# A change to a kernel

A Trainium2 kernel in raw Bass. Each change is traced through the code before it is run; then its result is given, and at the end why.

## The inputs

From the reference program:

~~~python
kernel_name = 'mk_macaron_d2_jaxref_r8_7416b0'
~~~

The reference program's inputs, by name, type and shape:

~~~text
L0_attn_x: float32 [4, 1024, 128]
L0_attn_Wq: float32 [128, 128]
L0_attn_bq: float32 [128]
L0_attn_Wk: float32 [128, 128]
L0_attn_bk: float32 [128]
L0_attn_Wv: float32 [128, 128]
L0_attn_bv: float32 [128]
L0_attn_Wo: float32 [128, 128]
L0_attn_bo: float32 [128]
L0_attn_projection: float32 [16, 32, 8]
L0_ffn_expert_sel: float32 [32, 128]
L0_ffn_keys: float32 [32, 128, 64]
L0_ffn_values: float32 [32, 64, 128]
L1_attn_P_q: float32 [16, 128, 64]
L1_attn_P_k: float32 [16, 128, 64]
L1_attn_P_v: float32 [16, 128, 64]
L1_attn_P_o: float32 [16, 128, 64]
L1_ffn_Wg: float32 [128, 8]
L1_ffn_W1: float32 [8, 128, 512]
L1_ffn_b1: float32 [8, 512]
L1_ffn_W2: float32 [8, 512, 128]
L1_ffn_b2: float32 [8, 128]
~~~

## The kernel

This version passes the check below. Parts that the changes do not touch are left out, as marked.

~~~python
from contextlib import ExitStack
import concourse.bass as bass
from concourse import mybir
F32 = mybir.dt.float32
F32R = mybir.dt.float32r
BF16 = mybir.dt.bfloat16
I32 = mybir.dt.int32
U32 = mybir.dt.uint32
ALU = mybir.AluOpType
ACT = mybir.ActivationFunctionType
AX = mybir.AxisListType
P = 128
BATCH, SEQ = 4, 1024
T = BATCH * SEQ
NT = T // P
BT = 4
BLK = BT * P
# ... lines 18 to 22 left out
NCH = H0 * FEAT0 // P
# ... lines 24 to 30 left out
H1, DK = 16, 64
NF2 = H1 * DK // P
QT = SEQ // P
LOGIT_SCALE = 8.0
# ... lines 35 to 40 left out
def build(nc, I, out):
    top = ExitStack()
    def sb(name, shape, dt, stack=top):
        return stack.enter_context(nc.sbuf_tensor(name, shape, dt))
    held = []
    def sem(name):
        held.append(nc.alloc_semaphore(name))
        return held[-1]
    def end_phase():
        nc.clear_and_free_semaphores(list(held))
        nc.all_engine_barrier()
        held.clear()
    x = sb("x", [P, NT, P], F32)
    xh = sb("xh", [P, T], F32R)
    xl = sb("xl", [P, T], F32R)
# ... lines 56 to 61 stand in the diff
    pick = sb("pick", [2 * LO_ROW, PICK], F32R)
    gate = sb("gate", [P, NT, 32], F32)
    ident = sb("ident", [P, P], F32)
    identb = sb("identb", [P, P], BF16)
    before = sb("before", [P, P], BF16)
    onesb = sb("onesb", [P, P], BF16)
    cmask = sb("cmask", [P, P], BF16)
# ... lines 69 to 73 left out
    st = sb("st", [P, BT, 6], F32)
    mv = sb("mv", [P, BT, 2], F32)
    var = sb("var", [P, BT], F32)
    rs = sb("rs", [P, BT], F32)
    rt = sb("rt", [P, BT], F32)
    ed = sb("ed", [P, 2, BT, P], F32)
    xn = ed[:, 0]
# ... lines 81 to 87 stand in the diff
    def tiles(k):
        return psum[:, k, :].rearrange("p (t d) -> p t d", t=BT)
    def blk(i, n=BLK):
        return bass.ds(i * n, n)
    x_in = I["L0_attn_x"].rearrange("b s d -> (b s) d").rearrange("(t p) d -> p t d", p=P)
    out_v = out.rearrange("b s d -> (b s) d").rearrange("(t p) d -> p t d", p=P)
    spare_v, spare_p = sb("spare_v", [P, 1], F32), sb("spare_p", [P, 1], F32)
    def apart(e, spare):
        e.tensor_tensor(spare[:], spare[:], spare[:], ALU.mult)
    LN_STEPS = 15
    def ln_step(e, i, k, step, xn_ready):
        if k > 0:
            e.wait_ge(step, (LN_STEPS - 1) * i + k)
        if k == 0:
            apart(e, spare_v)
# ... lines 103 to 151 left out
    setup_mem.close()
    aT = sb("aT", [P, BLK], F32, scope)
    vT = sb("vT", [P, BLK], F32, scope)
    sq = sb("sq", [P, BLK], F32, scope)
    nrm = sb("nrm", [P, BLK], F32, scope)
    an = sb("an", [P, BLK], F32, scope)
    feat = sb("feat", [P, NCH, BLK], F32, scope)
    den = sb("den", [P, BT, H0], F32, scope)
    o0 = sb("o0", [P, BT, P], F32, scope)
    o0T = sb("o0T", [P, BLK], F32, scope)
    scope.close()
    m_up = sb("m_up", [P, 2, NF1 * P], F32R)
    m_dn = sb("m_dn", [P, 2, NF1 * P], F32R)
# ... lines 165 to 170 stand in the diff
        consts, fixed, cast, wsplit = sem("consts"), sem("fixed"), sem("cast"), sem("wsplit")
        tr_done, tr_out, a_hi, selT_lo = sem("tr_done"), sem("tr_out"), sem("a_hi"), sem("selT_lo")
        step, xn_ready, xT_done, xh_done, xl_done = (sem("s_" + s) for s in (
            "step", "xn_ready", "xT_done", "xh_done", "xl_done"))
        zeroed, b2_zero = sem("zeroed"), sem("b2_zero")
        NLOAD = 17
        with nc.Block() as block:
            @block.sync
            def _(sp):
                for i in range(2):
                    sp.dma_start(x[:, blk(i, NT // 2), :], x_in[:, blk(i, NT // 2), :]).then_inc(x_load, 16)
                sp.dma_start(rawS[:], I["L0_ffn_expert_sel"]).then_inc(w_load, 16)
                sp.dma_start(rawU[:], I["L0_ffn_keys"].rearrange("e d f -> d e f")).then_inc(w_load, 16)
                sp.dma_start(rawD[:], I["L0_ffn_values"].rearrange("(j e) f d -> (e f) j d", e=2)).then_inc(w_load, 16)
                sp.dma_start(rawG[:], I["L1_ffn_Wg"]).then_inc(w_load, 16)
                sp.dma_start(rawB1[:], I["L1_ffn_b1"].rearrange("e (q p) -> (e q) p", p=P)).then_inc(w_load, 16)
                sp.wait_ge(b2_zero, 1)
                for k in range(2):
                    sp.dma_start(rawB2[LO_ROW * k:LO_ROW * k + E1, :], I["L1_ffn_b2"]).then_inc(w_load, 16)
                sp.dma_start(rawP[:], I["L0_attn_projection"].rearrange("(c h) f d -> (h f) c d", c=NCH)).then_inc(w_load, 16)
                for k, n in enumerate("qkv"):
                    sp.dma_start(rawA[:, k, :], I["L0_attn_W" + n]).then_inc(w_load, 16)
                    sp.dma_start(bcol[:, k:k + 1], I["L0_attn_b" + n].rearrange("(p a) -> p a", a=1)).then_inc(w_load, 16)
                sp.dma_start(wo0[:], I["L0_attn_Wo"]).then_inc(w_load, 16)
                sp.dma_start(borow[:], I["L0_attn_bo"].rearrange("(a p) -> a p", a=1)).then_inc(w_load, 16)
                sp.dma_start(gate[:, 0, 0:1], I["L0_attn_bo"].rearrange("(p a) -> p a", a=1)).then_inc(w_load, 16)
            @block.gpsimd
            def _(pool):
# ... lines 199 to 210 left out
                pool.tensor_copy(identb[:], ident[:]).then_inc(consts, 1)
# ... lines 212 to 246 left out
                for hi, lo, w in ((f_uph, f_upl, rawU[:].rearrange("p e f -> p (e f)")),
# ... lines 248 to 253 left out
                    pool.tensor_tensor(lo, w, hi.bitcast(F32), ALU.subtract).then_inc(wsplit, 1)
                pool.memset(gT[:].bitcast(F32), 0.0).then_inc(wsplit, 1)
            @block.tensor
            def _(pe):
                pe.wait_ge(w_load, 16 * NLOAD)
                pe.wait_ge(consts, 7)
                pe.transpose(bank(2)[:, 0:E0], rawS[:], ident[0:E0, 0:E0]).then_inc(tr_done, 1)
                pe.transpose(bank(3)[:, 0:NF1], rawB1[:], ident[0:NF1, 0:NF1]).then_inc(tr_done, 1)
# ... lines 262 to 271 left out
            def _(act):
                act.wait_ge(tr_done, 3)
                act.wait_ge(zeroed, 3)
                act.activation(selw[:, 0], bank(2)[:, 0:E0], ACT.Copy).then_inc(a_hi, 1)
                act.activation(wgw[:, 0], rawG[:], ACT.Copy).then_inc(a_hi, 1)
                act.activation(b1c[:], bank(3)[:, 0:NF1], ACT.Copy).then_inc(tr_out, 1)
                act.activation(pbd[:], bank(4), ACT.Copy).then_inc(tr_out, 1)
                with act.Fori(0, NB) as i:
                    act.wait_ge(xT_done, i + 1)
                    act.activation(xh[:, blk(i)], bank(0), ACT.Copy).then_inc(xh_done, 1)
            @block.vector
            def _(dve):
# ... lines 284 to 288 left out
                with dve.Fori(0, NB) as i:
# ... lines 290 to 292 left out
                    dve.tensor_tensor(xl[:, blk(i)], bank(0), xh[:, blk(i)].bitcast(F32),
                                      ALU.subtract).then_inc(xl_done, 1)
                dve.wait_ge(a_hi, 2)
                dve.tensor_tensor(selw[:, 1], bank(2)[:, 0:E0], selw[:, 0].bitcast(F32),
                                  ALU.subtract).then_inc(selT_lo, 1)
# ... lines 298 to 301 left out
    def product3(pe, dst, wh, wl, i, start=True, stop=True):
# ... lines 303 to 305 left out
    def route_ffn(ph, load_moe):
        names = ("logit_done", "gate_e", "gate_t", "g_in", "max_done", "idx_done", "eq_done", "val_done",
                 "gate_set", "gT_ps", "gT_hi", "gT_lo")
        S = {n: sem(f"{ph}_{n}") for n in names}
        gE = r[:, 0, :]
        eq = hg[:].rearrange("p a b -> p (a b)")[:, 0:BT * TOP0 * E0].rearrange("p (t k e) -> p t k e", t=BT, k=TOP0)
        with nc.Block() as block:
            @block.tensor
            def _(pe):
                with pe.Fori(0, NB) as i:
                    product3(pe, bank(0), routers[:, 0], routers[:, 1], i).then_inc(S["logit_done"], 1)
                    pe.wait_ge(S["gate_e"], i + 1)
                    for t in range(BT):
                        last = pe.transpose(tiles(1)[:, t, :], gE[:, t * P:(t + 1) * P], ident[:])
                    last.then_inc(S["gate_t"], 1)
                    pe.wait_ge(S["gate_set"], i + 1)
                    for t in range(BT):
                        last = pe.transpose(bank(2)[0:E0, t * P:(t + 1) * P], gsel[:, t, :], ident[:])
                    last.then_inc(S["gT_ps"], 1)
            @block.scalar
            def _(act):
                with act.Fori(0, NB) as i:
                    act.wait_ge(S["logit_done"], i + 1)
                    act.activation(gE, bank(0), ACT.Sigmoid).then_inc(S["gate_e"], 1)
                    act.wait_ge(S["gT_ps"], i + 1)
                    act.activation(gT[0:E0, blk(i)], bank(2)[0:E0, :], ACT.Copy).then_inc(S["gT_hi"], 1)
            @block.vector
            def _(dve):
# ... lines 334 to 359 left out
            if load_moe:
                m_load, m_cast, m_split = sem("m_load"), sem("m_cast"), sem("m_split")
                @block.sync
                def _(sp):
                    with sp.Fori(0, E1) as e:
                        sp.wait_ge(m_split, 2 * e)
                        sp.dma_start(ed[:, 0].rearrange("p t d -> p (t d)"),
                                     I["L1_ffn_W1"].rearrange("e d f -> d e f")[:, bass.ds(e, 1), :]
                                     .rearrange("d a f -> d (a f)")).then_inc(m_load, 16)
                        sp.dma_start(ed[:, 1],
                                     I["L1_ffn_W2"].rearrange("e (q p) d -> p (e q) d", p=P)[:, blk(e, BT), :]
                                     ).then_inc(m_load, 16)
                @block.gpsimd
                def _(pool):
                    with pool.Fori(0, E1) as e:
                        pool.wait_ge(m_load, 32 * e + 32)
                        for k, w in enumerate((m_up, m_dn)):
                            raw_w = ed[:, k].rearrange("p t d -> p (t d)")
                            apart(pool, spare_p)
                            pool.tensor_copy(w[:, 0, blk(e)], raw_w).then_inc(m_cast, 1)
                            pool.wait_ge(m_cast, 2 * e + k + 1)
                            pool.tensor_tensor(w[:, 1, blk(e)], raw_w, w[:, 0, blk(e)].bitcast(F32),
                                               ALU.subtract).then_inc(m_split, 1)
    def gated(ph, nf, up, dn, per_gate, func, bias, b2, scale, final):
        names = ("up_done", "g_done", "act_done", "hg_done", "hi_done", "lo_done", "dn_done", "oT_ready",
                 "back_done", "added", "xn_ready", "xT_done", "xh_done", "xl_done", "step", "stored")
        S = {n: sem(f"{ph}_{n}") for n in names}
        B_UP, B_G, B_OUT, B_BACK, B_XT = (0, 1), (2, 3), 4, 5, 6
# ... lines 388 to 396 left out
        def col(w, j):
            return w[:, j * P:(j + 1) * P]
        def picker(j):
            if per_gate > 1:
                at = j // per_gate * P
            else:
                at = 2 * j * P + 64 if 2 * j < E1 else E1 * P + (2 * j - E1) * 64
            return pick[:, at:at + P]
        with nc.Block() as block:
            @block.tensor
            def _(pe):
# ... lines 408 to 432 left out
                def back(i, first):
# ... lines 434 to 467 left out
            def _(act):
# ... lines 469 to 475 left out
                def high(i, j, first):
                    n = i * nf + j
                    act.wait_ge(S["hg_done"], n + 1)
                    if not first or j >= SLOTS:
                        act.wait_ge(S["dn_done"], n - SLOTS + 1)
                    act.activation(hh[:, j % SLOTS, :], hg[:, j % 2, :], ACT.Copy).then_inc(S["hi_done"], 1)
# ... lines 482 to 509 left out
            def _(dve):
# ... lines 511 to 554 left out
            def _(pool):
                def low(i, j, first):
                    n = i * nf + j
                    pool.wait_ge(S["hi_done"], n + 1)
                    if not first or j >= SLOTS:
                        pool.wait_ge(S["dn_done"], n - SLOTS + 1)
                    pool.tensor_tensor(hl[:, j % SLOTS, :], hg[:, j % 2, :], hh[:, j % SLOTS, :].bitcast(F32),
                                       ALU.subtract).then_inc(S["lo_done"], 1)
                for j in range(nf):
                    low(0, j, True)
                with pool.Fori(1, NB) as i:
                    for j in range(nf):
                        low(i, j, False)
            if final:
                @block.sync
                def _(sp):
                    for i in range(NB):
                        sp.wait_ge(S["added"], i + 1)
                        sp.dma_start(out_v[:, blk(i, BT), :], x[:, blk(i, BT), :]).then_inc(S["stored"], 16)
                    sp.wait_ge(S["stored"], 16 * NB)
    def linear_kv():
        names = ("k_done", "v_done", "aT_ready", "sq_ready", "vT_ready", "n_done", "root", "eps", "inv", "an_ready",
                 "vt_done", "v_ready", "f_done", "f_ready", "kv_done", "kv_read")
        S = {n: sem(f"a0_{n}") for n in names}
        B_K, B_V, B_N, B_VT, B_F, B_KV = 0, 1, 2, 3, (4, 5), 6
        kv = bank(B_KV)[:, 0:NCH * (KVW + 1)].rearrange("p (c w) -> p c w", c=NCH)
        UNROLL = SEQ // BLK
        with nc.Block() as block:
            @block.tensor
            def _(pe):
# ... lines 585 to 616 left out
            def _(act):
                with act.Fori(0, NB) as i:
                    act.wait_ge(S["k_done"], i + 1)
                    act.wait_ge(S["an_ready"], i)
                    act.activation(aT[:], bank(B_K), ACT.Identity, bias=bcol[:, 1:2]).then_inc(S["aT_ready"], 1)
                    act.activation(sq[:], bank(B_K), ACT.Square, bias=bcol[:, 1:2]).then_inc(S["sq_ready"], 1)
                    act.wait_ge(S["v_done"], i + 1)
                    act.wait_ge(S["vt_done"], i)
                    act.activation(vT[:], bank(B_V), ACT.Identity, bias=bcol[:, 2:3]).then_inc(S["vT_ready"], 1)
                    act.wait_ge(S["n_done"], i + 1)
                    act.activation(nrm[:], bank(B_N), ACT.Sqrt).then_inc(S["root"], 1)
            @block.vector
            def _(dve):
# ... lines 630 to 653 left out
    def linear_q():
# ... lines 655 to 657 left out
        S = {n: sem(f"a0q_{n}") for n in names}
        B_Q, B_N, B_F, B_OT, B_Y, B_XT, B_QKV = 0, 0, (4, 5), 3, 1, 2, (6, 7)
        UNROLL = SEQ // BLK
        W = KVW + HPC
        with nc.Block() as block:
            @block.tensor
            def _(pe):
                with pe.Fori(0, BATCH) as b:
                    for u in range(UNROLL):
                        i = b * UNROLL + u
                        pe.wait_ge(S["root"], i)
                        product3(pe, bank(B_Q), w0[:, 0, 0], w0[:, 1, 0], i).then_inc(S["q_done"], 1)
# ... lines 670 to 672 left out
                        for c in range(NCH):
# ... lines 674 to 676 left out
                            pe.matmul(bank(B_F[c % 2]), pbd[:, c * P:(c + 1) * P], an[:], start=True,
                                      stop=True).then_inc(S["f_done"], 1)
                        pe.wait_ge(S["f_ready"], i * NCH + NCH)
                        pe.wait_ge(S["o_ready"], i)
                        for t in range(BT):
                            for c in range(NCH):
                                at = (t % 2 * NCH + c) * W
# ... lines 684 to 695 left out
                        last.then_inc(S["y_done"], 1)
# ... lines 697 to 702 left out
            def _(act):
                with act.Fori(0, NB) as i:
                    act.wait_ge(S["q_done"], i + 1)
                    act.wait_ge(S["an_ready"], i)
                    act.activation(aT[:], bank(B_Q), ACT.Identity, bias=bcol[:, 0:1]).then_inc(S["aT_ready"], 1)
                    act.activation(sq[:], bank(B_Q), ACT.Square, bias=bcol[:, 0:1]).then_inc(S["sq_ready"], 1)
# ... lines 709 to 711 left out
                    act.activation(o0T[:], bank(B_OT), ACT.Copy).then_inc(S["oT_ready"], 1)
                    act.wait_ge(S["xT_done"], i + 1)
                    act.activation(xh[:, blk(i)], bank(B_XT), ACT.Copy).then_inc(S["xh_done"], 1)
            @block.vector
            def _(dve):
                with dve.Fori(0, NB) as i:
                    dve.wait_ge(S["root"], i + 1)
                    dve.tensor_scalar(nrm[:], nrm[:], NORM_EPS, None, ALU.add).then_inc(S["eps"], 1)
                    dve.wait_ge(S["eps"], i + 1)
                    dve.reciprocal(nrm[:], nrm[:]).then_inc(S["inv"], 1)
                    dve.wait_ge(S["inv"], i + 1)
                    dve.tensor_tensor(an[:], aT[:], nrm[:], ALU.mult).then_inc(S["an_ready"], 1)
                    for c in range(NCH):
                        dve.wait_ge(S["f_done"], i * NCH + c + 1)
                        dve.tensor_scalar(feat[:, c, :], bank(B_F[c % 2]), 0.0, YAT_EPS, ALU.max,
                                          ALU.add).then_inc(S["f_ready"], 1)
# ... lines 728 to 734 left out
                    dve.reciprocal(den[:], den[:]).then_inc(S["den_inv"], 1)
# ... lines 736 to 744 left out
                    dve.wait_ge(S["y_done"], i + 1)
                    xb = x[:, blk(i, BT), :]
                    dve.tensor_tensor(xb, xb, tiles(B_Y), ALU.add).then_inc(S["added"], 1)
# ... lines 748 to 750 left out
                    dve.tensor_tensor(xl[:, blk(i)], bank(B_XT), xh[:, blk(i)].bitcast(F32),
                                      ALU.subtract).then_inc(S["xl_done"], 1)
    def turn_gates(ph, n_exp):
        names = ("g_ready", "g_turned", "g_hi", "g_lo")
        S = {n: sem(f"{ph}_{n}") for n in names}
        with nc.Block() as block:
            @block.vector
            def _(dve):
                with dve.Fori(0, NB) as i:
                    dve.wait_ge(S["g_turned"], i)
                    dve.tensor_copy(gsel[:, :, 0:n_exp], gate[:, blk(i, BT), 0:n_exp]).then_inc(S["g_ready"], 1)
                    dve.wait_ge(S["g_hi"], i + 1)
                    dve.tensor_tensor(gT[LO_ROW:LO_ROW + n_exp, blk(i)], bank(0)[0:n_exp, :],
                                      gT[0:n_exp, blk(i)].bitcast(F32), ALU.subtract).then_inc(S["g_lo"], 1)
            @block.tensor
            def _(pe):
                with pe.Fori(0, NB) as i:
                    pe.wait_ge(S["g_ready"], i + 1)
                    pe.wait_ge(S["g_lo"], i)
                    for t in range(BT):
                        last = pe.transpose(bank(0)[0:n_exp, t * P:(t + 1) * P], gsel[:, t, 0:n_exp], ident[:])
                    last.then_inc(S["g_turned"], 1)
            @block.scalar
            def _(act):
                with act.Fori(0, NB) as i:
                    act.wait_ge(S["g_turned"], i + 1)
                    act.activation(gT[0:n_exp, blk(i)], bank(0)[0:n_exp, :], ACT.Copy).then_inc(S["g_hi"], 1)
    def route_moe(ph, load_vo):
        names = ("logit_done", "lg_ready", "lg_turned", "lg_in", "exp_done", "step", "m_ready", "counted")
        S = {n: sem(f"{ph}_{n}") for n in names}
        lgE = r[:, 0, :]
        N = NT * E1
        space = [hg[:, a, k * N:(k + 1) * N].rearrange("p (t e) -> p t e", t=NT) for a in range(2) for k in range(2)]
        L, G, A, M1 = space
# ... lines 785 to 793 stand in the diff
                with pe.Fori(0, NB) as i:
                    product3(pe, bank(0), routers[:, 0], routers[:, 1], i).then_inc(S["logit_done"], 1)
                    pe.wait_ge(S["lg_in"], i)
                    pe.wait_ge(S["lg_ready"], i + 1)
# ... lines 798 to 803 stand in the diff
                pe.matmul(bank(3), onesb[:], m16[:].rearrange("p t e -> p (t e)"), start=True,
# ... lines 805 to 813 stand in the diff
                with act.Fori(0, NB) as i:
                    act.wait_ge(S["logit_done"], i + 1)
                    act.wait_ge(S["lg_turned"], i)
# ... lines 817 to 822 stand in the diff
                        act.activation(o_h[:, k * BLK:(k + 1) * BLK], bank(4 + k), ACT.Copy).then_inc(o_hi, 1)
            @block.vector
            def _(dve):
                with dve.Fori(0, NB) as i:
                    dve.wait_ge(S["lg_turned"], i + 1)
                    dve.tensor_copy(L[:, blk(i, BT), :], tiles(1)[:, :, E0:E0 + E1]).then_inc(S["lg_in"], 1)
                dve.wait_ge(S["lg_in"], NB)
                n = 0
                def then(ins):
                    nonlocal n
# ... lines 833 to 835 left out
                def wide(v):
                    return v.unsqueeze(2).to_broadcast([P, NT, E1])
# ... lines 838 to 847 left out
                dve.wait_ge(S["exp_done"], 1)
# ... lines 849 to 871 left out
                then(dve.tensor_tensor(pos[:, :, E1:], pos[:, :, E1:],
                                       tot[:, NT - 1:NT, 0:E1].to_broadcast([P, NT, E1]), ALU.add))
                then(dve.tensor_scalar(pos, pos, float(CAP), None, ALU.is_lt))
                then(dve.tensor_tensor(A, M1, pos[:, :, 0:E1], ALU.mult))
                then(dve.tensor_tensor(B2, M2, pos[:, :, E1:], ALU.mult))
                then(dve.tensor_tensor(B2, A, B2, ALU.add))
                then(dve.tensor_tensor(A, M1, M2, ALU.add))
                then(dve.tensor_tensor(A, A, G, ALU.mult))
                then(dve.tensor_reduce(s1, A, AX.X, ALU.add))
                then(dve.tensor_scalar(s1, s1, GATE_EPS, None, ALU.add))
                then(dve.reciprocal(s2, s1))
                then(dve.tensor_tensor(G, G, B2, ALU.mult))
                then(dve.tensor_tensor(gate[:, :, 0:E1], G, wide(s2), ALU.mult))
                if load_vo:
                    for k in range(2):
                        dve.wait_ge(o_hi, k + 1)
# ... lines 888 to 1040 stand in the diff
                    for b in range(PER):
                        unit(h * PER + b, b, False, False)
                for b in range(PER):
# ... lines 1044 to 1087 stand in the diff
                    for b in range(PER):
# ... lines 1089 to 1103 stand in the diff
    setup()
    end_phase()
    route_ffn("r0", False)
    end_phase()
    gated("f0", final=False, **ffn)
    end_phase()
    linear_kv()
# ... lines 1111 to 1156 left out
~~~

## The check

Each version is built for the chip and then run in the instruction-level simulator with its race detector on. The run must end, and the outputs must be finite and agree with the reference within bounds. A version can fail by a data race, a semaphore race, a deadlock, NaN or inf, wrong values, a read of memory that it has not written, or a refusal by the build. The simulator fills memory that was never written with NaN and refuses most reads of bytes that still belong to an earlier tile.

## Change 1, to the kernel above

~~~diff
--- before.py
+++ after.py
@@ -56,6 +56,9 @@
     wreg = sb("wreg", [P, 4, 2048], F32R)
     r = sb("r", [P, 2, BLK], F32)
     hg = sb("hg", [P, 2, BLK], F32)
+    raw_mem = ExitStack()
+    raw_q, raw_k, raw_v, raw_o = (sb("raw_" + n, [P, H1 * DK], F32, raw_mem) for n in "qkvo")
+    raw_mem.close()
     hh = sb("hh", [P, SLOTS, BLK], F32R)
     hl = sb("hl", [P, SLOTS, BLK], F32R)
     gT = sb("gT", [2 * LO_ROW, T], F32R)
@@ -81,7 +84,7 @@
     oT = ed[:, 1].rearrange("p t d -> p (t d)")
     gtok = r[:, 1, 0:BT * E0].rearrange("p (t e) -> p t e", t=BT)
     gsel = r[:, 1, BT * E0:2 * BT * E0].rearrange("p (t e) -> p t e", t=BT)
-    raw = sb("raw", [P, 2, DK], F32)
+    hw = sb("hw", [P, 2, P], F32R)
     psum = top.enter_context(nc.psum_tensor("psum", [P, 8, BLK], F32))
     def bank(k):
         return psum[:, k, :]
@@ -165,6 +168,9 @@
     f_uph, f_upl = wreg[:, 0, :], wreg[:, 1, :]
     f_dnh, f_dnl = wreg[:, 2, :], wreg[:, 3, :]
     NV = H1 * DK
+    f_h, f_l = (wreg[:, k, :].rearrange("p (h d) -> p h d", h=H1) for k in (2, 3))
+    qkT = ed[0:DK, 0].rearrange("p t d -> p (t d)").rearrange("p (k d) -> p k d", k=4)
+    form = [ed[:, 1, 2 * k:2 * k + 2, :].rearrange("p t d -> p (t d)") for k in range(2)]
     v_h, v_l, o_h, o_l = (wreg[:, k // 2, (k % 2) * NV:(k % 2 + 1) * NV] for k in range(4))
     def setup():
         x_load, w_load = sem("x_load"), sem("w_load")
@@ -785,9 +791,11 @@
         B2, M2 = (r[:, 1, k * N:(k + 1) * N].rearrange("p (t e) -> p t e", t=NT) for k in range(2))
         small = st16[:]
         if load_vo:
-            v_load, o_load0, o_load1, v_cast, v_split, o_turned, o_hi, o_lo = (sem("vo_" + s) for s in (
-                "v_load", "o_load0", "o_load1", "v_cast", "v_split", "o_turned", "o_hi", "o_lo"))
-            o_load = (o_load0, o_load1)
+            v_load, o_load, v_cast, o_turned, o_hi, o_lo = (sem("vo_" + s) for s in (
+                "v_load", "o_load", "v_cast", "o_turned", "o_hi", "o_lo"))
+            qk_load, qk_turned, qkT_ready, f_done, f_out, f_hi, f_lo = (sem("qk_" + s) for s in (
+                "load", "turned", "ready", "f_done", "f_out", "f_hi", "f_lo"))
+            PAIRS = H1 // 2
         with nc.Block() as block:
             @block.tensor
             def _(pe):
@@ -798,6 +806,19 @@
                     for t in range(BT):
                         last = pe.transpose(tiles(1)[:, t, :], lgE[:, t * P:(t + 1) * P], ident[:])
                     last.then_inc(S["lg_turned"], 1)
+                if load_vo:
+                    pe.wait_ge(qk_load, 32)
+                    for g in range(PAIRS):
+                        for a in range(2):
+                            for k, w in enumerate((raw_q, raw_k)):
+                                last = pe.transpose(bank(6)[0:DK, (2 * a + k) * P:(2 * a + k + 1) * P],
+                                                    w[:, (2 * g + a) * DK:(2 * g + a + 1) * DK], ident[:])
+                        last.then_inc(qk_turned, 1)
+                        pe.wait_ge(qkT_ready, g + 1)
+                        for a in range(2):
+                            last = pe.matmul(bank(7)[:, a * P:(a + 1) * P], qkT[:, 2 * a, :], qkT[:, 2 * a + 1, :],
+                                             start=True, stop=True)
+                        last.then_inc(f_done, 1)
                 pe.wait_ge(S["m_ready"], 1)
                 pe.matmul(bank(2), before[:], m16[:].rearrange("p t e -> p (t e)"), start=True,
                           stop=True).then_inc(S["counted"], 1)
@@ -805,9 +826,10 @@
                           stop=True).then_inc(S["counted"], 1)
                 if load_vo:
                     for k in range(2):
-                        pe.wait_ge(o_load[k], 16)
+                        pe.wait_ge(o_load, 16)
                         for q in range(BT):
-                            last = pe.transpose(tiles(4 + k)[:, q, :], ed[:, k, q, :], ident[:])
+                            last = pe.transpose(tiles(4 + k)[:, q, :], raw_o[:, (k * BT + q) * P:(k * BT + q + 1) * P],
+                                                ident[:])
                         last.then_inc(o_turned, 1)
             @block.scalar
             def _(act):
@@ -817,6 +839,20 @@
                     act.activation(lgE, bank(0), ACT.Copy).then_inc(S["lg_ready"], 1)
                 act.wait_ge(S["step"], 2)
                 act.activation(G, A, ACT.Exp).then_inc(S["exp_done"], 1)
+                if load_vo:
+                    def forms(g, slot, first):
+                        act.wait_ge(qk_turned, g + 1)
+                        act.activation(qkT, bank(6)[0:DK, :].rearrange("p (k d) -> p k d", k=4), ACT.Copy
+                                       ).then_inc(qkT_ready, 1)
+                        act.wait_ge(f_done, g + 1)
+                        if not first:
+                            act.wait_ge(f_lo, g - 1)
+                        act.activation(form[slot], bank(7)[:, 0:2 * P], ACT.Copy, scale=LOGIT_SCALE).then_inc(f_out, 1)
+                    for g in range(2):
+                        forms(g, g, True)
+                    with act.Fori(1, PAIRS // 2) as g:
+                        for a in range(2):
+                            forms(2 * g + a, a, False)
                 if load_vo:
                     for k in range(2):
                         act.wait_ge(o_turned, k + 1)
@@ -888,153 +924,164 @@
                         dve.tensor_tensor(o_l[:, k * BLK:(k + 1) * BLK], bank(4 + k),
                                           o_h[:, k * BLK:(k + 1) * BLK].bitcast(F32), ALU.subtract).then_inc(o_lo, 1)
             if load_vo:
-                HH = H1 // 2
                 @block.sync
                 def _(sp):
-                    for k in range(2):
-                        sp.dma_start(ed[:, k].rearrange("p t (a v) -> p (t a) v", a=2),
-                                     I["L1_attn_P_v"].rearrange("h d v -> d h v")[:, k * HH:(k + 1) * HH, :]
-                                     ).then_inc(v_load, 16)
-                    for k in range(2):
-                        sp.wait_ge(v_split, k + 1)
-                        sp.dma_start(ed[:, k].rearrange("p t (a v) -> p (t a) v", a=2),
-                                     I["L1_attn_P_o"].rearrange("h d v -> d h v")[:, k * HH:(k + 1) * HH, :]
-                                     ).then_inc(o_load[k], 16)
+                    for w, n, loaded in ((raw_q, "q", qk_load), (raw_k, "k", qk_load), (raw_v, "v", v_load), (raw_o, "o", o_load)):
+                        sp.dma_start(w[:].rearrange("p (h v) -> p h v", h=H1),
+                                     I["L1_attn_P_" + n].rearrange("h d v -> d h v")).then_inc(loaded, 16)
                 @block.gpsimd
                 def _(pool):
-                    pool.wait_ge(v_load, 32)
-                    for k in range(2):
-                        w, to = ed[:, k].rearrange("p t d -> p (t d)"), slice(k * BLK, (k + 1) * BLK)
-                        pool.tensor_copy(v_h[:, to], w).then_inc(v_cast, 1)
-                        pool.wait_ge(v_cast, k + 1)
-                        pool.tensor_tensor(v_l[:, to], w, v_h[:, to].bitcast(F32), ALU.subtract).then_inc(v_split, 1)
+                    pool.wait_ge(v_load, 16)
+                    pool.tensor_copy(v_h, raw_v[:]).then_inc(v_cast, 1)
+                    pool.wait_ge(v_cast, 1)
+                    pool.tensor_tensor(v_l, raw_v[:], v_h.bitcast(F32), ALU.subtract)
+                    with pool.Fori(0, PAIRS // 2) as g:
+                        for a in range(2):
+                            two = bass.ds((2 * g + a) * 2 * P, 2 * P)
+                            pool.wait_ge(f_out, 2 * g + a + 1)
+                            apart(pool, spare_p)
+                            pool.tensor_copy(wreg[:, 2, two], form[a]).then_inc(f_hi, 1)
+                            pool.wait_ge(f_hi, 2 * g + a + 1)
+                            pool.tensor_tensor(wreg[:, 3, two], form[a], wreg[:, 2, two].bitcast(F32), ALU.subtract
+                                               ).then_inc(f_lo, 1)
     def softmax_diagonal():
-        names = ("raw_in", "w_cast", "w_ready", "p_done", "q_hi", "q_lo", "k_hi", "k_lo", "sc_done", "mx_done",
-                 "exp_done", "dg_done", "red_done", "rec_done", "p_set")
+        fold = [gate[:, k * NT // 2:(k + 1) * NT // 2, H1:].rearrange("p (t a) e -> p t a e", a=2) for k in range(2)]
+        diag = ed[:].rearrange("p k t d -> p (k t) d")
+        names = ("halved", "folded", "w_ready", "y_done", "y_hi", "y_lo", "sc_done", "mx_done", "exp_done", "dg_done", "red_done",
+                 "rec_done", "p_set")
         S = {n: sem(f"a1_{n}") for n in names}
-        spare = [wreg[:, 2 + k // 2, (k % 2) * SEQ:(k % 2 + 1) * SEQ] for k in range(4)]
-        for tile in (hh, hl):
-            flat = tile[:].rearrange("p s n -> p (s n)")
-            spare += [flat[:, 0:SEQ], flat[:, SEQ:2 * SEQ]]
-        Q2, KH, KL = spare[0:2], spare[2:4], spare[4:6]
-        hw = spare[6][:, 0:4 * P].rearrange("p (a s u v) -> p a s u v", a=2, s=2, u=2)
+        YH, YL = ([w[:].rearrange("p s n -> p (s n)")[:, k * SEQ:(k + 1) * SEQ] for k in range(2)] for w in (hh, hl))
         E = [r[:].rearrange("p s n -> p (s n)"), hg[:].rearrange("p s n -> p (s n)")]
-        HALF = QT // 2
-        BANKS = [(0, 1), (1, 1), (2, 1), (3, 1), (4, 2), (0, 2), (2, 2), (4, 2)]
-        FREED = [-2, -2, -1, -1, 0, 2, 4, 5]
-        B_Q, B_K = 6, 7
         PER = BATCH
-        def scores(q):
-            k, n = BANKS[q]
-            return psum[:, k:k + n, :].rearrange("p k n -> p (k n)")
+        ORDER = (7, 0, 1, 4, 6, 2, 5, 3)
+        Y_AT = {0: 1, 3: 0}
+        BIG = [n for n, q in enumerate(ORDER) if q >= BT]
+        PAIR = [k % 3 for k in range(PER * BT - 1)] + [1]
+        def scores(b, n):
+            q, odd = ORDER[n], b % 2
+            if q >= BT:
+                k = 2 * PAIR[b * BT + BIG.index(n)]
+                return psum[:, k:k + 2, :].rearrange("p k n -> p (k n)")
+            k = 7 - odd if q != 3 else 6 + odd
+            return bank(k)[:, P:] if q == 1 else bank(k)
+        def y_bank(b, half):
+            return bank(6 + b % 2)
+        def big_before(b, n):
+            k = b * BT + BIG.index(n)
+            d = next(d for d in range(1, PER * BT + 1) if PAIR[k - d] == PAIR[k])
+            back = BIG.index(n) - d
+            return QT * (back // BT) + BIG[back % BT]
         with nc.Block() as block:
-            @block.sync
-            def _(sp):
-                with sp.Fori(0, H1) as h:
-                    sp.wait_ge(S["w_ready"], h)
-                    for k, n in enumerate("qk"):
-                        sp.dma_start(raw[:, k, :], I["L1_attn_P_" + n].rearrange("h d v -> d h v")[:, bass.ds(h, 1), :]
-                                     .rearrange("d a v -> d (a v)")).then_inc(S["raw_in"], 16)
             @block.gpsimd
             def _(pool):
-                def split(h):
-                    pool.wait_ge(S["raw_in"], 32 * h + 32)
-                    apart(pool, spare_p)
-                    twice = raw[:].unsqueeze(2).to_broadcast([P, 2, 2, DK])
-                    pool.tensor_copy(hw[:, :, 0], twice).then_inc(S["w_cast"], 1)
-                    pool.wait_ge(S["w_cast"], h + 1)
-                    pool.tensor_tensor(hw[:, :, 1], twice, hw[:, :, 0].bitcast(F32), ALU.subtract
-                                       ).then_inc(S["w_ready"], 1)
-                def diagonals(u, first):
-                    for q in range(QT):
-                        n = u * QT + q
-                        pool.wait_ge(S["exp_done"], n + 1)
-                        if q % HALF == 0 and not (first and u == 0):
-                            pool.wait_ge(S["red_done"], 2 * u + q // HALF - 1)
-                        pool.tensor_tensor(ed[:, q // HALF, q % HALF, :], E[q % 2][:, q * P:(q + 1) * P], ident[:],
-                                           ALU.mult).then_inc(S["dg_done"], 1)
-                def head(h, first, last):
+                def quarter(k):
+                    return diag[:, :, 32 * k:32 * (k + 1)].rearrange("p t (a e) -> p t a e", a=2)
+                def weights(h):
+                    for k, w in enumerate((f_h, f_l)):
+                        last = pool.tensor_copy(hw[:, k], w[:, bass.ds(h, 1), :].rearrange("p a d -> p (a d)"))
+                    last.then_inc(S["w_ready"], 1)
+                def unit(u, b, first, turn):
+                    for n, q in enumerate(ORDER):
+                        pool.wait_ge(S["exp_done"], u * QT + n + 1)
+                        pool.tensor_tensor(diag[:, q, :], E[n % 2][:, q * P:(q + 1) * P], ident[:], ALU.mult
+                                           ).then_inc(S["dg_done"], 1)
+                        if n == 5 and turn is not None:
+                            pool.wait_ge(S["y_done"], 2 * (u + 2))
+                            apart(pool, spare_p)
+                            weights(turn)
+                    pool.wait_ge(S["dg_done"], u * QT + QT)
+                    pool.tensor_tensor(diag[:, :, 0:64], diag[:, :, 0:64], diag[:, :, 64:], ALU.add
+                                       ).then_inc(S["halved"], 1)
+                    pool.wait_ge(S["halved"], u + 1)
+                    if not first:
+                        pool.wait_ge(S["red_done"], u - 1)
+                    pool.tensor_tensor(fold[b % 2], quarter(0), quarter(1), ALU.add).then_inc(S["folded"], 1)
+                weights(0)
+                for b in range(PER):
+                    unit(b, b, b < 2, 1 if b == PER - 2 else None)
+                with pool.Fori(1, H1 - 1) as h:
                     for b in range(PER):
-                        if b == PER - 1 and not last:
-                            pool.wait_ge(S["p_done"], 4 * (h * PER + PER))
-                            split(h + 1)
-                        diagonals(h * PER + b, first)
-                split(0)
-                head(0, True, False)
-                with pool.Fori(1, H1 - 1) as h:
-                    head(h, False, False)
-                head(H1 - 1, False, True)
+                        unit(h * PER + b, b, False, h + 1 if b == PER - 2 else None)
+                for b in range(PER):
+                    unit((H1 - 1) * PER + b, b, False, None)
             @block.tensor
             def _(pe):
-                def project(u, b, half, first):
+                def product(u, b, half):
                     at = bass.ds(b * SEQ + half * BLK, BLK)
-                    for k, bk in enumerate((B_Q, B_K)):
-                        if not (first and half == 0):
-                            pe.wait_ge(S["q_lo"] if k == 0 else S["k_lo"], 2 * u + half)
-                        wh, wl = (hw[:, k, s].rearrange("p u v -> p (u v)") for s in range(2))
-                        pe.matmul(bank(bk), wh, xl[:, at], start=True, stop=False)
-                        pe.matmul(bank(bk), wl, xh[:, at], start=False, stop=False)
-                        pe.matmul(bank(bk), wh, xh[:, at], start=False, stop=True).then_inc(S["p_done"], 1)
-                def logits(u, s, q, first):
-                    n = u * QT + q
-                    if not (first and FREED[q] <= 0):
-                        pe.wait_ge(S["exp_done"], u * QT + FREED[q])
-                        pe.wait_ge(S["mx_done"], u * QT + FREED[q])
-                    dst, width = scores(q), (q + 1) * P
+                    dst = y_bank(b + 1, half)
+                    pe.matmul(dst, hw[:, 0], xl[:, at], start=True, stop=False)
+                    pe.matmul(dst, hw[:, 1], xh[:, at], start=False, stop=False)
+                    pe.matmul(dst, hw[:, 0], xh[:, at], start=False, stop=True).then_inc(S["y_done"], 1)
+                def logits(u, b, n, first):
+                    q, s = ORDER[n], b % 2
+                    if q >= BT and not (first and big_before(b, n) < 0):
+                        pe.wait_ge(S["exp_done"], u * QT + big_before(b, n) + 1)
+                    if n == ORDER.index(0) and not first:
+                        pe.wait_ge(S["exp_done"], u * QT)
+                    if q == 2:
+                        pe.wait_ge(S["exp_done"], u * QT + ORDER.index(1) + 1)
+                    if q == 3 and not last_unit:
+                        pe.wait_ge(S["y_lo"], 2 * u + 4)
+                    dst, width = scores(b, n), (q + 1) * P
+                    yh, yl = YH[s][:, q * P:(q + 1) * P], YL[s][:, q * P:(q + 1) * P]
                     for a in range(0, width, BLK):
                         z = min(a + BLK, width)
-                        pe.matmul(dst[:, a:z], Q2[s][:, q * P:(q + 1) * P], KL[s][:, a:z], start=True, stop=False)
-                        last = pe.matmul(dst[:, a:z], Q2[s][:, q * P:(q + 1) * P], KH[s][:, a:z], start=False,
-                                         stop=(z < width))
-                    last = pe.matmul(dst[:, q * P:width], identb[:], cmask[:], start=False, stop=True)
-                    last.then_inc(S["sc_done"], 1)
-                def unit(u, b, first, last):
-                    pe.wait_ge(S["q_lo"], 2 * u + 2)
-                    pe.wait_ge(S["k_lo"], 2 * u + 2)
-                    for q in range(QT):
-                        logits(u, b % 2, q, first)
-                        if q in (1, 4) and not last:
-                            if b == PER - 1 and q == 1:
-                                pe.wait_ge(S["w_ready"], u // PER + 2 if isinstance(u, int) else next_head + 1)
-                            project(u + 1, (b + 1) % PER, 0 if q == 1 else 1, False)
-                next_head = None
+                        at = bass.ds(b * SEQ + a, z - a)
+                        pe.matmul(dst[:, a:z], yh, xl[:, at], start=True, stop=False)
+                        pe.matmul(dst[:, a:z], yl, xh[:, at], start=False, stop=False)
+                        pe.matmul(dst[:, a:z], yh, xh[:, at], start=False, stop=(z < width))
+                    pe.matmul(dst[:, q * P:width], identb[:], cmask[:], start=False, stop=True
+                              ).then_inc(S["sc_done"], 1)
+                def unit(u, b, first, last, w_count):
+                    nonlocal last_unit
+                    last_unit = last
+                    for n in range(QT):
+                        if n == 0:
+                            pe.wait_ge(S["y_lo"], 2 * u + 2)
+                        logits(u, b, n, first)
+                        if n in Y_AT and not last:
+                            if n == 0:
+                                if not first:
+                                    pe.wait_ge(S["exp_done"], u * QT - QT + ORDER.index(2) + 1)
+                                if b == PER - 1:
+                                    pe.wait_ge(S["w_ready"], w_count)
+                            else:
+                                pe.wait_ge(S["y_lo"], 2 * u + 3)
+                            product(u + 1, (b + 1) % PER, Y_AT[n])
+                last_unit = False
                 pe.wait_ge(S["w_ready"], 1)
-                project(0, 0, 0, True)
-                project(0, 0, 1, False)
+                product(0, 0, 1)
+                pe.wait_ge(S["y_lo"], 1)
+                product(0, 0, 0)
                 for b in range(PER):
-                    unit(b, b, b == 0, False)
+                    unit(b, b, b == 0, False, 2)
                 with pe.Fori(1, H1 - 1) as h:
-                    next_head = h + 1
                     for b in range(PER):
-                        unit(h * PER + b, b, False, False)
+                        unit(h * PER + b, b, False, False, h + 2)
                 for b in range(PER):
-                    unit((H1 - 1) * PER + b, b, False, b == PER - 1)
+                    unit((H1 - 1) * PER + b, b, False, b == PER - 1, H1)
             @block.scalar
             def _(act):
-                def high(u, s, half, first):
+                def high(u, b, half, first):
                     to = slice(half * BLK, (half + 1) * BLK)
-                    act.wait_ge(S["p_done"], 4 * u + 2 * half + 1)
+                    act.wait_ge(S["y_done"], 2 * u + (2 - half))
                     if not first:
                         act.wait_ge(S["sc_done"], (u - 1) * QT)
-                    act.activation(Q2[s][:, to], bank(B_Q), ACT.Copy, scale=LOGIT_SCALE).then_inc(S["q_hi"], 1)
-                    act.wait_ge(S["p_done"], 4 * u + 2 * half + 2)
-                    act.activation(KH[s][:, to], bank(B_K), ACT.Copy).then_inc(S["k_hi"], 1)
+                    act.activation(YH[b % 2][:, to], y_bank(b + 1, half), ACT.Copy).then_inc(S["y_hi"], 1)
                 def unit(u, b, first, last):
-                    for q in range(QT):
-                        n = u * QT + q
-                        act.wait_ge(S["mx_done"], n + 1)
-                        if not (first and q < 2):
-                            act.wait_ge(S["dg_done"], n - 1)
-                        width = (q + 1) * P
-                        if q == 0 and not (first or (isinstance(u, int) and u < 2)):
-                            act.wait_ge(S["rec_done"], 2 * u - 2)
-                        act.activation(E[q % 2][:, 0:width], scores(q)[:, 0:width], ACT.Exp,
+                    for n, q in enumerate(ORDER):
+                        if n in Y_AT and not last:
+                            high(u + 1, b + 1, Y_AT[n], first)
+                        act.wait_ge(S["mx_done"], u * QT + n + 1)
+                        if not (first and n < 2):
+                            act.wait_ge(S["dg_done"], u * QT + n - 1)
+                        if n == 0 and not (isinstance(u, int) and u < 2):
+                            act.wait_ge(S["rec_done"], u - 1)
+                        act.activation(E[n % 2][:, 0:(q + 1) * P], scores(b, n)[:, 0:(q + 1) * P], ACT.Exp,
                                        bias=nmax[:, b % 2, q:q + 1],
                                        accum_out=esum[:, b % 2, q:q + 1]).then_inc(S["exp_done"], 1)
-                        if q in (1, 4) and not last:
-                            high(u + 1, (b + 1) % 2, 0 if q == 1 else 1, isinstance(u, int) and u == 0)
+                high(0, 0, 1, True)
                 high(0, 0, 0, True)
-                high(0, 0, 1, True)
                 for b in range(PER):
                     unit(b, b, b == 0, False)
                 with act.Fori(1, H1 - 1) as h:
@@ -1044,44 +1091,33 @@
                     unit((H1 - 1) * PER + b, b, False, b == PER - 1)
             @block.vector
             def _(dve):
-                def low(u, s, half):
+                def low(u, b, half):
                     to = slice(half * BLK, (half + 1) * BLK)
-                    dve.wait_ge(S["q_hi"], 2 * u + half + 1)
-                    dve.scalar_tensor_tensor(Q2[s][DK:P, to], bank(B_Q)[DK:P, :], LOGIT_SCALE,
-                                             Q2[s][DK:P, to].bitcast(F32), ALU.mult, ALU.subtract).then_inc(S["q_lo"], 1)
-                    dve.wait_ge(S["k_hi"], 2 * u + half + 1)
-                    dve.tensor_tensor(KL[s][:, to], bank(B_K), KH[s][:, to].bitcast(F32), ALU.subtract
-                                      ).then_inc(S["k_lo"], 1)
-                def weights(u, h, b, half):
-                    qs = slice(half * HALF, (half + 1) * HALF)
-                    m = 2 * u + half
-                    dve.wait_ge(S["dg_done"], u * QT + (half + 1) * HALF)
-                    dve.tensor_reduce(dsum[:, half, :], ed[:, half], AX.X, ALU.add).then_inc(S["red_done"], 1)
-                    dve.wait_ge(S["exp_done"], u * QT + (half + 1) * HALF)
-                    dve.reciprocal(rsum[:, half, :], esum[:, b % 2, qs]).then_inc(S["rec_done"], 1)
-                    dve.wait_ge(S["red_done"], m + 1)
-                    dve.wait_ge(S["rec_done"], m + 1)
-                    t0 = b * QT + half * HALF
-                    col = h if isinstance(h, int) else None
-                    dst = gate[:, t0:t0 + HALF, col:col + 1] if col is not None else gate[:, t0:t0 + HALF, bass.ds(h, 1)]
-                    dve.tensor_tensor(dst.rearrange("p t a -> p (t a)"), dsum[:, half, :], rsum[:, half, :],
-                                      ALU.mult).then_inc(S["p_set"], 1)
+                    dve.wait_ge(S["y_hi"], 2 * u + (2 - half))
+                    dve.tensor_tensor(YL[b % 2][:, to], y_bank(b + 1, half), YH[b % 2][:, to].bitcast(F32), ALU.subtract
+                                      ).then_inc(S["y_lo"], 1)
+                def weights(u, h, b):
+                    dve.wait_ge(S["exp_done"], u * QT + QT)
+                    dve.reciprocal(rsum[:], esum[:, b % 2, :]).then_inc(S["rec_done"], 1)
+                    dve.wait_ge(S["folded"], u + 1)
+                    dve.tensor_reduce(dsum[:], fold[b % 2], AX.XY, ALU.add).then_inc(S["red_done"], 1)
+                    dve.wait_ge(S["rec_done"], u + 1)
+                    dve.wait_ge(S["red_done"], u + 1)
+                    dst = gate[:, b * QT:(b + 1) * QT, bass.ds(h, 1)].rearrange("p t a -> p (t a)")
+                    dve.tensor_tensor(dst, dsum[:], rsum[:], ALU.mult).then_inc(S["p_set"], 1)
                 def unit(u, h, b, first, last):
-                    for q in range(QT):
-                        n = u * QT + q
-                        dve.wait_ge(S["sc_done"], n + 1)
-                        if not (first or (isinstance(u, int) and u < 2)) and q == 0:
+                    for n, q in enumerate(ORDER):
+                        dve.wait_ge(S["sc_done"], u * QT + n + 1)
+                        if n == 0 and not (isinstance(u, int) and u < 2):
                             dve.wait_ge(S["exp_done"], (u - 1) * QT)
-                        dve.tensor_reduce(nmax[:, b % 2, q:q + 1], scores(q)[:, 0:(q + 1) * P], AX.X, ALU.max,
+                        dve.tensor_reduce(nmax[:, b % 2, q:q + 1], scores(b, n)[:, 0:(q + 1) * P], AX.X, ALU.max,
                                           negate=True).then_inc(S["mx_done"], 1)
-                        if q in (1, 4) and not last:
-                            low(u + 1, (b + 1) % 2, 0 if q == 1 else 1)
-                        if q == 2 and not first:
-                            weights(u - 1, (h if b else h - 1), (b - 1) % PER, 1)
-                        if q == 6:
-                            weights(u, h, b, 0)
+                        if n in Y_AT and not last:
+                            low(u + 1, b + 1, Y_AT[n])
+                        if n == 4 and not first:
+                            weights(u - 1, h if b else h - 1, (b - 1) % PER)
+                low(0, 0, 1)
                 low(0, 0, 0)
-                low(0, 0, 1)
                 for b in range(PER):
                     unit(b, 0, b, b == 0, False)
                 with dve.Fori(1, H1 - 1) as h:
@@ -1089,15 +1125,15 @@
                         unit(h * PER + b, h, b, False, False)
                 for b in range(PER):
                     unit((H1 - 1) * PER + b, H1 - 1, b, False, b == PER - 1)
-                weights(H1 * PER - 1, H1 - 1, PER - 1, 1)
+                weights(H1 * PER - 1, H1 - 1, PER - 1)
     st16 = r[:, 0, NT * E1:NT * E1 + 3 * NT].rearrange("p (k t) -> p k t", k=3)
     m16 = r[:, 0, 0:NT * E1].bitcast(BF16).rearrange("p (t e) -> p t e", t=NT)
     p16 = gate[:].rearrange("p (k t) (a e) -> p k (t a) e", k=2, e=2 * E1)
     iota8 = sb("iota8", [P, E1], F32)
     nmax = sb("nmax", [P, 2, QT], F32)
     esum = sb("esum", [P, 2, QT], F32)
-    dsum = sb("dsum", [P, 2, QT // 2], F32)
-    rsum = sb("rsum", [P, 2, QT // 2], F32)
+    dsum = sb("dsum", [P, QT], F32)
+    rsum = sb("rsum", [P, QT], F32)
     ffn = dict(nf=NF0, up=(f_uph, f_upl), dn=(f_dnh, f_dnl), per_gate=1, func=ACT.Relu, bias=None, b2=None, scale=0.5)
     moe = dict(nf=NF1, up=(m_up[:, 0], m_up[:, 1]), dn=(m_dn[:, 0], m_dn[:, 1]), per_gate=F1 // P, func=ACT.Gelu,
                bias=b1c, b2=b2w, scale=0.5)
~~~

### Trace

1. The diff, in order.
 - `raw_q..raw_o` (4 x 4 KiB) are allocated and released before `hh`.
 - `raw` (512 B) becomes `hw` (1 KiB).
 - New views: `f_h`/`f_l` in wreg 2/3, `qkT` in ed[0:64, 0], `form` in ed[:, 1].
 - `route_moe`: new semaphores, PE transposes into bank 6, matmuls into bank 7, ACT `forms`, Pool split, four DMAs; ed staging removed.
 - `softmax_diagonal`: one form per head replaces Q and K. New `ORDER`, `PAIR`, Y banks 6/7, Pool folds into gate columns 16..31.
 - `dsum`/`rsum` become [P, QT].

2. Who owns the raw bytes? The old slicing of `hh` to 2*SEQ needs SLOTS >= 4, so `hh` and `hl` cover at least 16 KiB, all four raw tensors. The printed `route_moe` lines touch r, hg, gate, ed, wreg and PSUM, not `hh` or `hl`. A phase barrier precedes. Growth is 512 B. `pos` and `tot` are defined in left-out lines.

3. DMA counts. `qk_load` receives 16 twice and PE waits 32. `v_load` and `o_load` each receive 16 and are waited at 16. Only full counts are used, as the Trainium skill's DMA page requires.

4. Forms, g=0. Four transposes of [128,64] fill bank 6, partitions 0..63. ACT copies to `qkT`, and PE waits `qkT_ready` 1, then writes two 128-column products into bank 7. The second `start=True` clears bits, not the finished data. ACT waits `f_done` 1 and copies 256 columns. At g=1, could PE overwrite bank 7 early? It waits `qkT_ready` 2, whose copy follows the first form copy on ACT's FIFO. Slot reuse at g=2 waits `f_lo` 1, and at g=7 waits 6. Each is the count two pairs back, so the slots are safe.

5. Pool split. Pair 7 uses wreg[:, 2, 1792:2048], and `f_h` reads head 15 at 1920:2048. V uses wreg 0 and O wreg 1, so these are disjoint. The first fp32 copy, RAW wait and subtraction are ordered by `v_cast` and `f_hi`. The O transposes take columns (4k+q)*128, the same head pairs as before.

6. Does the algebra hold? The form is 8 * Pq Pk^T. `hw.T @ x` gives y[e,t], and `yh.T @ x` gives the logits. The causal mask still lands in the last 128 columns. Hi/lo cross terms are kept. No value fault follows.

7. Y start-up. Half 1 raises `y_done` to 1, ACT waits 2-1=1, and DVE then raises `y_lo` to 1. PE waits 1 before half 0 overwrites bank 7. In unit 0 the next Y goes to bank 6 at n=0, half 0 waits `y_lo` 3 at n=3, and q=3 waits 4. ACT runs `high` before exp, and DVE runs `low` after max, so no cycle appears. In unit 1, Y goes to bank 7 after `exp_done` 6, which is unit 0's q=2. These waits are correct.

8. Big scores. BIG is [0,3,4,6]. PAIR is 0,1,2 repeated five times, then 1. In unit 0 q=5 reuses pair 0 and waits exp 1. Unit 1 q=7 takes pair 1 and waits 8-5+1=4. Later b=0, q=4 waits 8u-1, the previous q=5. The final q=5 takes pair 1 and waits 8u+4. All match the previous reader.

9. Head turn. Pool at b=2, n=5 waits `y_done` 2*(u+2), covering the b=3 product, then copies `hw`. PE at b=3 waits `w_ready` 2 for head 0 and h+2 in the loop. The last unit issues no product. `last_unit` is bound in the PE function. The counts agree.

10. Fold and statistics. Diag writes reach `dg_done` 8(u+1) before halving, and `halved` u+1 precedes the quarter sum. Fold slot reuse waits `red_done` u-1. Gate columns 16..31 do not overlap the column written by DVE. `esum` reuse waits `rec_done` u-1, and `nmax` waits the exps of u-2. E reuse waits `dg_done` n-1. All are two units or two blocks back, as needed.

11. Small scores remain. `return bank(k)[:, P:] if q == 1 else bank(k)` puts q=0 and q=1 of an even unit both in bank 7: columns 0..127 and 128..383. Is q=1's write ordered after q=0's readers? At n=1 PE may wait `exp_done` u*8, which concerns the previous unit, and then raises `sc_done` to 8u+2. At n=2 the conditions in `logits` are q >= BT, `ORDER.index(0)`, q == 2 and q == 3, and none applies. PE therefore writes bank 7 at once.

12. Who reads q=0 then? DVE waits `sc_done` 8u+2 and reduces bank 7 columns 0..127. ACT reads the same columns after `mx_done` 8u+2. Neither is ordered against PE's q=1 matmuls on all 128 partitions. DVE's max of q=1 may also meet ACT's exp of q=0 in the bank. Odd units repeat this in bank 6. The 128-column shift separates bytes, not banks. The Trainium skill's PSUM page says disjoint columns of one bank and quadrant still collide, and that the guard must be by bank. By contrast q=2 waits for q=1's exp.

13. Weighing. Slots, counts and head turns close. The one open place is the unordered sharing of a bank by q=0 and q=1, present in every unit from the first. The byte ranges are disjoint, so the forecast depends on the conflict being judged by bank; the check names a PSUM bank conflict as a race. The version is expected to fail there, with real uncertainty about that granularity.

Verdict before the run: it fails with a data race (chance of passing: 50 in 100).

### Result

The version failed with a data race.

~~~text
PsumBankConflict: PSUM bank conflict (core 0): DVE READ(psum) and the earlier PE WRITE(psum) both use PSUM bank 7, partitions 0-31, and nothing orders them: the earlier instruction is PE instruction #4552 and engine DVE is only synchronized with PE instructions through #4548.
Prior Instruction I-8706 :  PE Matmult out=[dt.float32@psum_set+3840:[[4096, 128], [1, 128]]] in=[dt.bfloat16@cmask_set:[[128, 128], [1, 128]], dt.bfloat16@identb_set:[[128, 128], [1, 128]]] start_tensor_calc=False stop_tensor_calc=True tile_size=(128, 128) tile_position=(0, 0)  update:S[a1_sc_done]++1
Current Instruction I-10001 : DVE TensorReduce wait:S[a1_sc_done]>=2 out=[dt.float32@nmax_set:[[16, 128], [1, 1]]] in=[dt.float32@psum_set+3584:[[4096, 128], [1, 128]]] op=AluOpType.max axis=AxisListType.X negate=True  update:S[a1_mx_done]++1
~~~

## Trying a fix

Steps 11 and 12 found it. In unit 0, PE #4552 is the mask matmul of q=1 (offset 3840, columns 128..255 of its block) in bank 7; DVE's `a1_sc_done`>=2 reduction is q=0's, at offset 3584, synchronized only through #4548.

~~~diff
--- before.py
+++ after.py
@@ -1019,6 +1019,6 @@
                     if n == ORDER.index(0) and not first:
                         pe.wait_ge(S["exp_done"], u * QT)
-                    if q == 2:
-                        pe.wait_ge(S["exp_done"], u * QT + ORDER.index(1) + 1)
+                    if q in (1, 2):
+                        pe.wait_ge(S["exp_done"], u * QT + ORDER.index(q - 1) + 1)
                     if q == 3 and not last_unit:
                         pe.wait_ge(S["y_lo"], 2 * u + 4)
~~~

For q=1 the wait is `exp_done` 8u+2; that exp reads q=0 after `mx_done`, so both readers precede PE's write. Neither ACT nor DVE needs q=1 to finish q=0, and `product` at n=0 is already issued, so no cycle appears. The wait of q=2 is unchanged. Bank reuse by Y, q=3 and the pairs recounts cleanly; left-out later phases and accuracy remain risks, but passing is likely. Chance of passing: 85 in 100.

The patched version failed with a data race.

~~~text
RaceCondition: Single-core race (core 0)
WRITE(ed) without proper synchronization with prior op READ(ed) which is Pool instruction #654, but this WRITE is only synchronized with Pool instructions through #653.
Prior Instruction I-8330 :  PL TensorTensor wait:S[a1_halved]>=1 out=[dt.float32@gate_set+16:[[1024, 128], [32, 16], [1, 16]]] in=[dt.float32@ed_set:[[1024, 128], [128, 8], [1, 32]], dt.float32@ed_set+32:[[1024, 128], [128, 8], [1, 32]]] op=AluOpType.add  update:S[a1_folded]++1
Current Instruction I-8332 :  PL TensorTensor wait:S[a1_exp_done]>=9 out=[dt.float32@ed_set+896:[[1024, 128], [1, 128]]] in=[dt.float32@r_set+896:[[1024, 128], [1, 128]], dt.float32@ident_set:[[128, 128], [1, 128]]] op=AluOpType.mult  update:S[a1_dg_done]++1
~~~

### A second try, on top of the first

The bank conflict no longer shows: unit 0's eight exps have run, and a fault it hid now appears. Pool #654 is unit 0's fold, waiting `a1_halved`>=1 and reading all eight blocks of `diag` in `quarter(0)` and `quarter(1)`. The current instruction, waiting `a1_exp_done`>=9, is unit 1 at n=0: q=7, 7*128 = 896, written to `diag[:, 7, :]`. It overwrites columns 896..959 that the fold reads, but is ordered only through #653, the halving behind `halved`. Queue order alone does not count as the fold's completion. The change moved this reading from DVE to Pool and dropped the old `red_done` guard on the write. The repair must make Pool await `folded` before the next unit; placing it after the fold covers every unit and loop boundary.

~~~diff
--- before.py
+++ after.py
@@ -997,4 +997,5 @@
                         pool.wait_ge(S["red_done"], u - 1)
                     pool.tensor_tensor(fold[b % 2], quarter(0), quarter(1), ALU.add).then_inc(S["folded"], 1)
+                    pool.wait_ge(S["folded"], u + 1)
                 weights(0)
                 for b in range(PER):
~~~

Each fold raises `folded` by one, so u+1 counts this unit's fold and the next unit's `diag` writes follow its reads. The wait depends only on the Pool instruction before it, so it adds no cycle; DVE's wait on the same count stays valid. Pool's other reuses have `dg_done`, `halved` or `red_done` between them. Later units and left-out phases have not been reached, so a further hidden fault is the main risk. Chance of passing: 83 in 100.

The patched version passed the check.

Both runs bear the causes out: each message went after its wait, and the patched version passed; it was not run on a chip. The waits order both reported pairs. They give up overlap of q=1's matmuls with q=0's reads, and of the fold with the next unit's `diag` writes. The last forecast's list of Pool guards omits `hw`, whose reuse rests on `pool.wait_ge(S["y_done"], 2 * (u + 2))`.

## Why change 1 failed

The Trainium skill's PSUM page gives the deciding rule: different engines must be ordered by bank and quadrant, even at disjoint columns. Before the change, `BANKS` gave q=0 and q=1 separate banks, and the `FREED` waits guarded reuse.

The second rule is that a Pool instruction overwriting what the Pool instruction just before it reads needs a wait on that read's completion in this check.

The page measures wrong reads and an error status for bank overlaps, so a chip could be harmed by the first fault where the accesses overlap in time. In the second pair both Pool instructions start at partition 0, so the same Q7 core serves a given partition in both, and a core takes up the next instruction only when it has finished its share of the one before. On that ground a chip would keep this read before the write, and the second wait answers the check.

The trace in hindsight. Steps 11 and 12 decided the first fault, with the right pair, the bank and the missing wait.
Step 13 is wrong in two clauses: the check as printed names a data race and a semaphore race, but no PSUM bank conflict, and the bank shared by q=0 and q=1 was not "the one open place", since the `diag` overwrite was open too.
The result settles step 13's doubt whether the conflict is judged by bank: columns 0..127 and 256..383 were reported as one conflict.
Step 12's second meeting, DVE's max of q=1 with ACT's exp of q=0, was never reported; the patched version orders it, since PE writes q=1 only after that exp.
Step 10 did not test the next unit's `diag` writes against the quarter sum that reads `diag`, and the waits it lists do not cover that pair. The second run showed that the check asks for a wait there, and the patched version supplies it.
Step 2 left `pos` and `tot` open, as their definitions are left out.

To carry over. When a change packs two score blocks into one PSUM bank at disjoint columns, check that each block's DVE and ACT reads are ordered against the other block's PE writes, and against each other, by bank and quadrant. When it moves a buffer's last read to the engine that rewrites the buffer, check that something still orders the completion of that read before the next write.
